# A change to a kernel

A Trainium2 kernel in raw Bass. Each change is traced through the code before it is run; then its result is given, and at the end why.

## The inputs

From the reference program:

~~~python
kernel_name = 'mk_seq_postln_d1_jaxref_r8_254fb9'
_drawn_inputs = setup_inputs
def setup_inputs(seed: int=0):
    np.random.seed(seed)
    _w = jnp.asarray
    def _L0_attn_setup():
        import jax, jax.numpy as jnp
        import numpy as np
        NUM_HEADS = 16
        HIDDEN = 128
        HEAD = HIDDEN // NUM_HEADS
        key = jax.random.key(seed)
        k1, k2 = jax.random.split(key)
        embeddings = jax.random.normal(k1, (4, 256, HIDDEN), dtype=jnp.float32)
        w_qkv = jax.random.normal(k2, (HIDDEN, 3 * HIDDEN), dtype=jnp.float32) * (1.0 / np.sqrt(HIDDEN))
        return {'embeddings': embeddings, 'w_qkv': w_qkv}
    _L0_attn_in = _L0_attn_setup()
    def _L0_ffn_setup():
        import jax, jax.numpy as jnp
        import numpy as np
        B, S, D = (2, 64, 128)
        E, K, I = (16, 8, 128)
        I_SH = 128
        ROUTE_SCALE = 2.826
        key = jax.random.key(seed)
        ks = jax.random.split(key, 8)
        s = 0.02
        return {'x': jax.random.normal(ks[0], (B, S, D), dtype=jnp.float32), 'gate_w': jax.random.normal(ks[1], (E, D), dtype=jnp.float32) * s, 'expert_bias': jnp.zeros((E,), dtype=jnp.float32), 'w_gate': jax.random.normal(ks[2], (E, I, D), dtype=jnp.float32) * s, 'w_up': jax.random.normal(ks[3], (E, I, D), dtype=jnp.float32) * s, 'w_down': jax.random.normal(ks[4], (E, D, I), dtype=jnp.float32) * s, 'shared_gate_w': jax.random.normal(ks[5], (I_SH, D), dtype=jnp.float32) * s, 'shared_up_w': jax.random.normal(ks[6], (I_SH, D), dtype=jnp.float32) * s, 'shared_down_w': jax.random.normal(ks[7], (D, I_SH), dtype=jnp.float32) * s}
    _L0_ffn_in = _L0_ffn_setup()
    _d = {'L0_attn_embeddings': _L0_attn_in['embeddings'], 'L0_attn_w_qkv': _L0_attn_in['w_qkv'], 'L0_ffn_gate_w': _L0_ffn_in['gate_w'], 'L0_ffn_expert_bias': _L0_ffn_in['expert_bias'], 'L0_ffn_w_gate': _L0_ffn_in['w_gate'], 'L0_ffn_w_up': _L0_ffn_in['w_up'], 'L0_ffn_w_down': _L0_ffn_in['w_down'], 'L0_ffn_shared_gate_w': _L0_ffn_in['shared_gate_w'], 'L0_ffn_shared_up_w': _L0_ffn_in['shared_up_w'], 'L0_ffn_shared_down_w': _L0_ffn_in['shared_down_w']}
    _x0 = _d['L0_attn_embeddings']
    _d['L0_attn_embeddings'] = jax.random.normal(jax.random.fold_in(jax.random.key(seed), 1), (8, 512, 128), dtype=_x0.dtype)
    del _x0
    return _d
def setup_inputs(seed=0):
    import zlib
    import numpy as np
    out = dict(_drawn_inputs(seed))
    spreads = {'L0_ffn_expert_bias': (0.0, 0.8)}
    factors = {'L0_ffn_gate_w': 8.0,
     'L0_ffn_w_gate': 8.0,
     'L0_ffn_w_up': 8.0,
     'L0_ffn_w_down': 8.0,
     'L0_ffn_shared_gate_w': 8.0,
     'L0_ffn_shared_up_w': 8.0,
     'L0_ffn_shared_down_w': 8.0}
    for name, (base, spread) in spreads.items():
        noise = np.random.default_rng([zlib.crc32(name.encode()), seed]).standard_normal(out[name].shape)
        drawn = base * np.exp(spread * noise) if base else spread * noise
        out[name] = jnp.asarray(drawn.astype(out[name].dtype))
    for name, factor in factors.items():
        out[name] = (out[name] * factor).astype(out[name].dtype)
    return out
~~~

## The kernel

This version passes the check below. Parts that the changes do not touch are left out, as marked.

~~~python
import math
from contextlib import ExitStack
import concourse.bass as bass
from concourse import mybir
F32 = mybir.dt.float32
F32R = mybir.dt.float32r
ALU = mybir.AluOpType
ACT = mybir.ActivationFunctionType
AX_X = mybir.AxisListType.X
P = 128
BATCHES, SEQ, HIDDEN = 8, 512, 128
HEADS, HEAD = 16, 8
TILES = SEQ // P
GROUP = 4
GROUPS = HEADS // GROUP
# ... lines 16 to 19 left out
AHEAD = 2
UNIT = TILES * GROUP
SCORES = GROUPS * UNIT
# ... lines 23 to 59 left out
def used_in(use, first, last, ahead=False):
# ... lines 61 to 72 left out
def bank_user_before(use, first, last, ahead=False):
# ... lines 74 to 87 left out
EXPERTS, TOP_K = 16, 8
NETS = EXPERTS + 1
# ... lines 90 to 94 left out
DMA = 16
ATT_SCALE = 1.0 / math.sqrt(HIDDEN)
# ... lines 97 to 104 left out
def slot_loads(g, units):
    return DMA * 2 * (units - (g == 0))
def build(nc, x, xT, w_qkv, w_unit, w_nets, w_downs, gate_wT, expert_bias, out):
# ... lines 108 to 111 left out
    out_tiles = out.rearrange("b (t p) d -> p (b t) d", p=P)
    with ExitStack() as whole:
        def keep(name, shape, dt=F32):
            return whole.enter_context(nc.sbuf_tensor(name, shape, dt))
        stream = keep("stream", [P, BATCHES * TILES, HIDDEN])
        nets_high = keep("nets_high", [P, NETS, 2, P], F32R)
        nets_low = keep("nets_low", [P, NETS, 2, P], F32R)
        nets_down = keep("nets_down", [P, NETS, P])
        downs_high = keep("downs_high", [P, SPLITS, P], F32R)
        downs_low = keep("downs_low", [P, SPLITS, P], F32R)
        ident = keep("ident", [P, P])
# ... lines 123 to 150 left out
class RouteState:
    def __init__(self, nc, ctx, combine_rows):
        def sb(name, shape, dt=F32):
            return ctx.enter_context(nc.sbuf_tensor(name, shape, dt))
        def sem(name):
            return ctx.enter_context(nc.semaphore(name))
# ... lines 157 to 161 left out
        self.stats = sb("stats", [P, 2, TILES, 6])
        self.moments = sb("moments", [P, 2, TILES, 2])
        self.shifted = sb("shifted", [P, 2, TILES])
        self.scale = sb("scale", [P, 2, TILES])
        self.table = sb("table", [P, 1])
        self.minus_half = sb("minus_half", [P, TILES])
        self.epsilon = sb("epsilon", [P, TILES])
# ... lines 169 to 189 left out
        self.moments_ready = [sem("moments_in"), sem("moments_out")]
        self.shifted_ready = [sem("shifted_in"), sem("shifted_out")]
        self.scale_ready = [sem("scale_in"), sem("scale_out")]
        self.x1_ready = sem("x1_ready")
        self.x1_kept = sem("x1_kept")
# ... lines 195 to 208 left out
class ContextState:
    def __init__(self, nc, ctx):
# ... lines 211 to 216 left out
        self.ps_turned = ctx.enter_context(nc.psum_tensor("ps_turned", [P, SEQ], F32))
        self.ps_sum = ctx.enter_context(nc.psum_tensor("ps_sum", [P, SEQ], F32))
        self.context_step = ctx.enter_context(nc.semaphore("context_step"))
        self.exp_done = ctx.enter_context(nc.semaphore("exp_done"))
# ... lines 221 to 229 left out
        self.ps_gate = [c.ps_bank[LAST_BANK["first gate", 0]], c.ps_k[1]]
        self.ps_up = [c.ps_bank[LAST_BANK["first up", 0]], c.ps_k[2], c.ps_bank[2]]
        self.ps_y = c.ps_k[0]
# ... lines 233 to 236 left out
    last = pe.matmul(dst[:], nets_high[:, s, j, :], r.x1T_high[:], start=False, stop=False)
    if with_low:
        last = pe.matmul(dst[:], nets_high[:, s, j, :], r.x1T_low[:], start=False, stop=True)
# ... lines 240 to 243 left out
        last = pe.matmul(dst[:, t * P:(t + 1) * P], c.context_T[:, odd, t * P:(t + 1) * P], ident[:],
                         start=True, stop=True)
    last.then_inc(c.turned, 1)
def stage_context(act, c, pair, src, wait_ready):
# ... lines 248 to 251 left out
    act.copy(c.context_raw[:], turned[:, :, :, 0:HEAD + 1]).then_inc(c.staged, 1)
# ... lines 253 to 257 left out
def add_context(pool, c, stream, pair, b, second, wait_added=True):
# ... lines 259 to 261 left out
    for j in range(PAIR):
        pool.tensor_tensor(c.context[:, :, j],
# ... lines 264 to 266 left out
                           ALU.mult).then_inc(c.ready, 1)
    pool.wait_ge(c.ready, PAIR * (pair + 1))
    n = PAIR * GROUP * HEAD
    cols = stream[:, bass.ds(b * TILES, TILES), second * n:(second + 1) * n]
    pool.tensor_tensor(cols, cols, c.context[:].rearrange("p t j h e -> p t (j h e)"),
                       ALU.add).then_inc(c.added, 1)
def take_moments(dve, r, tile, i):
    for t in range(TILES):
        dve.bn_stats(r.stats[:, i, t, :], tile(t))
    dve.drain()
    for t in range(TILES):
        last = dve.bn_aggr(r.moments[:, i, t, :], r.stats[:, i, t, :])
    last.then_inc(r.moments_ready[i], 1)
def take_scale(pool, r, b, i):
    pool.wait_ge(r.moments_ready[i], b + 1)
    pool.tensor_tensor(r.shifted[:, i, :], r.moments[:, i, :, 1], r.epsilon[:], ALU.add
                       ).then_inc(r.shifted_ready[i], 1)
    pool.wait_ge(r.shifted_ready[i], b + 1)
    pool.tensor_tensor(r.scale[:, i, :], r.shifted[:, i, :], r.minus_half[:], ALU.pow
                       ).then_inc(r.scale_ready[i], 1)
def normalise(dve, r, dst, tile, b, i, done):
    dve.wait_ge(r.scale_ready[i], b + 1)
    for t in range(TILES):
        last = dve.tensor_scalar(dst[:, t, :], tile(t), r.moments[:, i, t, 0:1], r.scale[:, i, t:t + 1],
                                 ALU.subtract, ALU.mult)
# ... lines 292 to 294 left out
def normalise_stream(dve, r, stream, b, first):
    if not first:
        dve.wait_ge(r.x1_turned, b)
        dve.wait_ge(r.x1_kept, b)
    normalise(dve, r, r.x1, stream_tile(stream, b), b, 0, r.x1_ready)
def keep_x1(pool, r, stream, b):
    pool.wait_ge(r.x1_ready, b + 1)
    pool.tensor_tensor(stream[:, bass.ds(b * TILES, TILES), :], r.x1[:],
                       r.ones[:].rearrange("p (t d) -> p t d", t=TILES), ALU.mult).then_inc(r.x1_kept, 1)
# ... lines 304 to 306 left out
        last = pe.transpose(dst[:, t * P:(t + 1) * P], r.x1[:, t, :], ident[:])
    last.then_inc(r.x1_turned, 1)
def copy_x1T(act, r, src, b, first):
# ... lines 310 to 313 left out
    act.copy(r.x1T[:], src[:]).then_inc(r.x1T_ready, 1)
def round_x1T(act, r):
    act.copy(r.x1T_high[:], r.x1T[:]).then_inc(r.x1T_highs, 1)
def split_x1T(dve, r, b):
    dve.wait_ge(r.x1T_highs, b + 1)
    dve.tensor_tensor(r.x1T_low[:], r.x1T[:], r.x1T_high[:].bitcast(F32), ALU.subtract
                      ).then_inc(r.x1T_split, 1)
def gate(pe, r, dst, b):
    pe.wait_ge(r.x1T_ready, b + 1)
    for t in range(TILES):
        last = pe.matmul(dst[:, t * EXPERTS:(t + 1) * EXPERTS], r.x1T[:, t * P:(t + 1) * P],
                         r.gate_w[:], start=True, stop=True)
    last.then_inc(r.gates_ready, 1)
def decay_gates(act, r, src, b):
    act.wait_ge(r.gates_ready, b + 1)
    act.activation(r.decay[:].rearrange("p t e -> p (t e)"), src[:, 0:TILES * EXPERTS], ACT.Exp,
                   scale=-1.0).then_inc(r.decayed, 1)
def select_experts(dve, r, b, part):
    if part == 0:
        dve.wait_ge(r.decayed, b + 1)
        dve.tensor_scalar(r.decay1[:], r.decay[:], 1.0, None, ALU.add)
        dve.drain()
        dve.reciprocal(r.score[:], r.decay1[:])
        dve.drain()
        dve.tensor_tensor(r.select[:], r.score[:],
                          r.bias[:].unsqueeze(1).to_broadcast([P, TILES, EXPERTS]), ALU.add)
        dve.drain()
    if part == 1:
        for t in range(TILES):
            dve.max(r.top[:, t, :], r.select[:, t, :])
        dve.drain()
        for t in range(TILES):
            dve.match_replace(r.struck[:, t, :], r.top[:, t, :], r.select[:, t, :], STRUCK)
        dve.drain()
    if part == 2:
        dve.tensor_tensor(r.chosen[:], r.struck[:], r.select[:], ALU.not_equal)
        dve.drain()
        dve.tensor_tensor(r.picked[:], r.chosen[:], r.score[:], ALU.mult)
        dve.drain()
        dve.tensor_reduce(r.total[:], r.picked[:], AX_X, ALU.add)
        dve.drain()
        dve.reciprocal(r.inverse[:], r.total[:])
        dve.drain()
        dve.scalar_tensor_tensor(out=r.combine[:], in0=r.picked[:], scalar=ROUTE_SCALE,
                                 in1=r.inverse[:].unsqueeze(2).to_broadcast([P, TILES, EXPERTS]),
                                 op0=ALU.mult, op1=ALU.mult).then_inc(r.combine_ready, 1)
def turn_combine(pe, r, ident, dst, b):
    pe.wait_ge(r.combine_ready, b + 1)
    for t in range(TILES):
        last = pe.transpose(dst[0:EXPERTS, t * P:(t + 1) * P], r.combine[:, t, :], ident[:])
    last.then_inc(r.combine_turned, 1)
def copy_combine(act, r, src, b, first):
# ... lines 366 to 369 left out
    act.copy(r.combine_T[:], src[0:EXPERTS, :]).then_inc(r.combine_copied, 1)
# ... lines 371 to 374 left out
def load_weights(sp, r, i):
    sp.dma_start(r.weights[:, 4 * i:4 * i + 4, :],
                 r.combine_rows[4 * i:4 * i + 4, :].unsqueeze(0).to_broadcast([P, 4, SEQ])
                 ).then_inc(r.weights_loaded[i], DMA)
def attention(nc, whole, r, c, f, stream, nets_high, nets_low, nets_down, downs_high, downs_low, ident, x_tiles, xT,
              w_qkv, w_unit, w_nets, w_downs, gate_wT, expert_bias, q_rows, k_rows):
    with ExitStack() as ctx:
        def sb(name, shape, dt=F32):
            return ctx.enter_context(nc.sbuf_tensor(name, shape, dt))
        def sem(name):
            return whole.enter_context(nc.semaphore(name))
        q_aug = sb("q_aug", [P, GROUPS, SEQ], F32R)
        k_aug = sb("k_aug", [P, GROUPS, SEQ], F32R)
        v_ones = sb("v_ones", [P, GROUPS, TILES, GROUP, 32])
        probs = sb("probs", [P, TILES, GROUP, SEQ])
        xT_sb = sb("xT_sb", [P, SEQ])
        w_sb = sb("w_sb", [P, 3 * HIDDEN])
        w_unit_sb = sb("w_unit_sb", [P, 2, P])
        unit_high = sb("unit_high", [P, 2, SEQ], F32R)
        unit_part = sb("unit_part", [P, 2, SEQ])
# ... lines 395 to 397 left out
        qk_raw = sb("qk_raw", [P, 2, SEQ])
        qk_high = sb("qk_high", [P, 2, SEQ], F32R)
        qk_low = sb("qk_low", [P, 2, SEQ], F32R)
# ... lines 401 to 405 left out
        ps_bank = c.ps_bank + [c.ps_turned]
# ... lines 407 to 428 left out
        stream_loaded = [sem(f"stream_loaded{part}") for part in range(GROUPS)]
# ... lines 430 to 442 left out
        slot_loaded = [sem(f"slot_loaded{g}") for g in range(GROUPS)]
# ... lines 444 to 456 left out
        def sync(sp):
            def load_xT(column):
                sp.dma_start(xT_sb[:], xT[:, bass.ds(column, SEQ)]).then_inc(xT_loaded, DMA)
            def load_slot(g):
                sp.dma_start(k_aug[:, g, :].bitcast(F32),
                             k_rows[g * GROUP:(g + 1) * GROUP].rearrange("h r s -> (h r) s")
                             ).then_inc(slot_loaded[g], DMA)
                sp.dma_start(q_aug[:, g, :].bitcast(F32),
                             q_rows[g * GROUP:(g + 1) * GROUP].rearrange("h r s -> (h r) s")
                             ).then_inc(slot_loaded[g], DMA)
# ... lines 467 to 486 left out
            def load_stream(part):
                n = BATCHES * TILES // GROUPS
                sp.dma_start(stream[:, part * n:(part + 1) * n, :], x_tiles[:, part * n:(part + 1) * n, :]
                             ).then_inc(stream_loaded[part], DMA)
            def load_consts():
                sp.dma_start(r.gate_w[:], gate_wT).then_inc(r.consts_loaded, DMA)
                sp.dma_start(r.bias[:], expert_bias.unsqueeze(0).to_broadcast([P, EXPERTS])
                             ).then_inc(r.consts_loaded, DMA)
                sp.dma_start(nets_down[:].rearrange("p n d -> p (n d)"), w_downs).then_inc(r.downs_loaded, DMA)
            def body(b, first=False, last=False):
                for g in range(GROUPS):
                    u = GROUPS * b + g
                    if g == 0 and not last:
                        column = (b + 1) * SEQ
# ... lines 501 to 504 left out
                    if not last or g == 0:
                        if not (first and g == 0):
                            sp.wait_ge(scores_k, UNIT * u)
                        if g > 0:
                            sp.wait_ge(rows_written, 6 * DMA * (b + 2))
                        load_slot((g + 3) % GROUPS)
                    if not last or g < GROUPS - 1:
                        spread_shift(u + 1, (g + 1) % GROUPS)
# ... lines 513 to 516 left out
                    if g == 0 and not last:
                        sp.wait_ge(slot_loaded[3], slot_loads(3, b + 1))
# ... lines 519 to 532 left out
            with sp.Fori(1, BATCHES - 1) as b:
                body(b)
            body(BATCHES - 1, last=True)
# ... lines 536 to 538 left out
        def gpsimd(pool):
            def place_v(u, g):
                at = V_COLUMN[g % PAIR]
                pool.tensor_tensor(v_ones[:, g, :, :, at:at + HEAD],
# ... lines 543 to 545 left out
                                   ALU.mult).then_inc(v_placed, 1)
            def split_shift(u):
                pool.wait_ge(shift_staged, u + 1)
                pool.wait_ge(shift_loaded, 2 * DMA * u)
                pool.tensor_tensor(shift[:, 0, :], shift_raw[:], r.ones[0:GROUP * TILES, 0:P], ALU.mult
                                   ).then_inc(shift_high, 1)
                pool.wait_ge(shift_high, u + 1)
                pool.tensor_tensor(shift[:, 1, :], shift_raw[:], shift[:, 0, :].bitcast(F32), ALU.subtract
                                   ).then_inc(shift_split, 1)
            def split_qk(b, i):
                pool.wait_ge(qk_staged, 2 * (b - 1) + i + 1)
                pool.wait_ge(rows_written, 6 * DMA * b)
                pool.tensor_tensor(qk_high[:, i, :], qk_raw[:, i, :], r.ones[:], ALU.mult
                                   ).then_inc(qk_highs, 1)
                pool.wait_ge(qk_highs, 2 * b + i + 1)
                pool.tensor_tensor(qk_low[:, i, :], qk_raw[:, i, :], qk_high[:, i, :].bitcast(F32), ALU.subtract
# ... lines 562 to 564 left out
            def split_net(e):
# ... lines 566 to 568 left out
                pool.tensor_tensor(high, net_raw[:], r.ones[:, 0:2 * P], ALU.mult).then_inc(net_high, 1)
                pool.wait_ge(net_high, e + 1)
                pool.tensor_tensor(low, net_raw[:], high.bitcast(F32), ALU.subtract).then_inc(net_split, 1)
                pool.wait_ge(net_split, e + 1)
            def split_downs():
                odd = nets_down[:, 1:, :].rearrange("p (j two) d -> p j two d", two=2)[:, :, 0, :]
                ones = r.ones[:, 0:P].unsqueeze(1).to_broadcast([P, SPLITS, P])
                pool.wait_ge(r.downs_loaded, DMA)
                pool.tensor_tensor(downs_high[:], odd, ones, ALU.mult).then_inc(r.downs_high_made, 1)
                pool.wait_ge(r.downs_high_made, 1)
                pool.tensor_tensor(downs_low[:], odd, downs_high[:].bitcast(F32), ALU.subtract
                                   ).then_inc(r.downs_split, 1)
            def body(b, first=False, last=False):
                for g in range(GROUPS):
                    u = GROUPS * b + g
                    if not (last and g == GROUPS - 1):
                        split_shift(u + 1)
                    if not (first and g == 0) and not (last and g > 0):
                        pool.wait_ge(context_step, 4 * u)
                        pool.wait_ge(v_staged, b + 1 if g == 0 else b + 2)
                        place_v(u + 3, (g + 3) % GROUPS)
# ... lines 590 to 592 left out
                    if last and g == 2:
                        take_scale(pool, r, 0, 0)
                        keep_x1(pool, r, stream, 0)
                    if g == 2 and not first:
                        for loaded in stream_loaded[1:]:
                            pool.wait_ge(loaded, DMA)
                        add_context(pool, c, stream, 2 * b - 1, b - 1, 1)
                    if g == 3:
                        if first:
                            pool.wait_ge(stream_loaded[0], DMA)
                        add_context(pool, c, stream, 2 * b, b, 0, not first)
# ... lines 604 to 611 left out
                    elif last and g < 2:
                        split_net(NETS - 2 + g)
                        if g == 0:
                            load_net(NETS - 1)
            pool.memset(ident[:], 0.0).then_inc(ident_zeroed, 1)
            pool.wait_ge(ident_zeroed, 1)
            pool.affine_select(out=ident[:], in_=ident[:], compare_op=ALU.not_equal, fill=1.0,
# ... lines 619 to 621 left out
            for g in range(GROUPS):
# ... lines 623 to 625 left out
            pool.memset(r.minus_half[:], -0.5).then_inc(r.consts_set, 1)
            pool.memset(r.epsilon[:], EPS).then_inc(r.consts_set, 1)
            pool.wait_ge(v_pads_set, 1 + GROUPS)
            pool.wait_ge(r.consts_set, 3)
            pool.wait_ge(v_staged, 1)
            for g in range(GROUPS):
# ... lines 632 to 634 left out
            with pool.Fori(1, BATCHES - 1) as b:
                body(b)
            body(BATCHES - 1, last=True)
        def scalar(act):
            def copy_context(pair, odd, first):
# ... lines 640 to 642 left out
                act.copy(c.context_T[:, odd, :], ps_ctx[:]).then_inc(c.copied, 1)
            def stage_shift(u, src):
                act.wait_ge(maxima_turned, u + 1)
                act.wait_ge(shift_split, u)
                act.copy(shift_raw[:], src[0:GROUP * TILES, 0:P]).then_inc(shift_staged, 1)
            def first_shift(src):
                act.wait_ge(maxima_turned, 1)
                act.copy(shift_raw[:], src[0:GROUP * TILES, 0:P]).then_inc(shift_staged, 1)
                act.copy(shift[:, 0, :], src[0:GROUP * TILES, 0:P]).then_inc(shift_high, 1)
            def stage_qk(b, i, src):
                act.wait_ge(qk_projected, 2 * b + i + 1)
                act.wait_ge(qk_split, 2 * (b - 1) + i + 1)
                act.copy(qk_raw[:, i, :], src[:]).then_inc(qk_staged, 1)
            def first_unit_high(i, src):
                act.wait_ge(unit_projected, i + 1)
                act.copy(unit_high[:, i, :], src[:]).then_inc(unit_highs, 1)
            def first_qk(i, src):
                act.wait_ge(qk_projected, i + 1)
                act.copy(qk_high[:, i, :], src[:]).then_inc(qk_highs, 1)
            def stage_v(b, src, first):
                act.wait_ge(v_projected, b + 1)
                if not first:
                    act.wait_ge(v_placed, GROUPS * b)
                act.copy(v_stage[:].rearrange("p t d -> p (t d)"), src[:]).then_inc(v_staged, 1)
            def body(b, first=False, last=False):
                for g in range(GROUPS):
                    u = GROUPS * b + g
                    for t in range(TILES):
                        for h in range(GROUP):
                            i = UNIT * g + 4 * t + h
                            if h == 0 and not (first and g == 0):
                                act.wait_ge(context_step, TILES * (u - 1) + t + 1)
                            act.wait_ge(scores_k, SCORES * b + i + 1)
                            act.activation(probs[:, t, h, :], score_slot(i, last)[:], ACT.Exp,
                                           scale=ATT_SCALE).then_inc(exp_done, 1)
# ... lines 678 to 709 left out
            with act.Fori(1, BATCHES - 1) as b:
                body(b)
            body(BATCHES - 1, last=True)
        def vector(dve):
            def take_maximum(u, b, i, parity, wait_turned):
                if wait_turned:
                    dve.wait_ge(maxima_turned, u - 1)
                dve.wait_ge(scores_q, SCORES * b + i + 1)
                h, t = q_head_tile(i)
                dve.tensor_reduce(maxima[:, parity, TILES * h + t:TILES * h + t + 1],
                                  bank("q", (i - UNIT * AHEAD) % SCORES)[:],
                                  AX_X, ALU.max).then_inc(scores_q_used, 1)
            def first_shift_low():
                dve.wait_ge(shift_high, 1)
                dve.tensor_tensor(shift[:, 1, :], shift_raw[:],
                                  shift[:, 0, :].bitcast(F32), ALU.subtract).then_inc(shift_split, 1)
            def first_qk_low(i, src):
                dve.wait_ge(qk_highs, i + 1)
                dve.tensor_tensor(qk_low[:, i, :], src[:], qk_high[:, i, :].bitcast(F32),
                                  ALU.subtract).then_inc(qk_split, 1)
            def take_row_kinds():
                dve.wait_ge(ident_set, 1)
                dve.tensor_reduce(row_kind[:], ident[:].rearrange("p (h r d) -> p r h d", h=GROUP, r=ROWS // HEAD),
                                  mybir.AxisListType.XY, ALU.add).then_inc(row_kinds, 1)
                dve.wait_ge(row_kinds, 1)
                dve.tensor_scalar(high_sign[:], row_kind[:], -2.0, 1.0, ALU.mult, ALU.add).then_inc(row_signs, 1)
                dve.memset(pad_value[:, 0:1], 0.0).then_inc(row_signs, 1)
                dve.tensor_scalar(pad_value[:, 1:2], row_kind[:, 3:4], -1.0, None, ALU.mult).then_inc(row_signs, 1)
                dve.wait_ge(row_signs, 3)
            def first_unit_rows(i, src, rows):
                low = 1 + i
                dve.wait_ge(unit_highs, i + 1)
                dve.tensor_scalar(unit_part[:, i, :], unit_high[:, i, :].bitcast(F32), high_sign[:, low:low + 1],
                                  pad_value[:, i:i + 1], ALU.mult, ALU.add).then_inc(unit_parts, 1)
                dve.wait_ge(unit_parts, i + 1)
                dve.scalar_tensor_tensor(rows[:, 0, :], src[:], row_kind[:, low:low + 1], unit_part[:, i, :],
                                         ALU.mult, ALU.add).then_inc(unit_rows, 1)
            def body(b, first=False, last=False):
                for g in range(GROUPS):
                    u = GROUPS * b + g
                    maxima_of_next = not last or g < AHEAD
                    for i in range(UNIT):
                        if maxima_of_next:
                            take_maximum(u + AHEAD, b, UNIT * (g + AHEAD) + i, g % 2, i == 0)
                        at = UNIT * g + i
                        if at == 32 and last:
                            take_moments(dve, r, stream_tile(stream, 0), 0)
                            normalise_stream(dve, r, stream, 0, True)
# ... lines 758 to 772 left out
            for u in range(AHEAD):
                for i in range(UNIT):
                    take_maximum(u, 0, UNIT * u + i, u, False)
# ... lines 776 to 780 left out
            with dve.Fori(1, BATCHES - 1) as b:
                body(b)
            body(BATCHES - 1, last=True)
        def tensor(pe):
            def score_q(i):
                g = i // UNIT
                h, t = q_head_tile(i)
                rows = slice(h * ROWS, (h + 1) * ROWS)
                return pe.matmul(bank("q", (i - UNIT * AHEAD) % SCORES)[:], q_aug[rows, g, t * P:(t + 1) * P],
                                 k_aug[rows, g, :], start=True, stop=True).then_inc(scores_q, 1)
            def score_k(i, last):
                g, t, h = i // UNIT, i // 4 % 4, i % 4
                rows = slice(h * ROWS, (h + 1) * ROWS)
                return pe.matmul(score_slot(i, last)[:], k_aug[rows, g, t * P:(t + 1) * P], q_aug[rows, g, :],
                                 start=True, stop=True).then_inc(scores_k, 1)
            def weigh_values(u, g, t, pairs_before):
                pe.wait_ge(exp_done, UNIT * u + GROUP * (t + 1))
# ... lines 798 to 807 left out
            def wait_bank(use, b, first=False, last=False, ahead=False):
                user = bank_user_before(use, first, last, ahead)
                if user is None:
                    return
                (what, n), ago = user
                b = b - ago
                if what == "q":
                    pe.wait_ge(scores_q_used, SCORES * b + n + UNIT * AHEAD + 1)
                if what == "max":
                    pe.wait_ge(shift_staged, GROUPS * b + n + 2)
                if what == "context":
                    pe.wait_ge(c.staged, 2 * b + n)
                if what == "qk":
                    pe.wait_ge(qk_staged, 2 * b + n + 1)
                if what == "v":
                    pe.wait_ge(v_staged, b + 2)
            def turn_maxima(u, parity, dst):
                pe.wait_ge(scores_q_used, UNIT * (u + 1))
                pe.transpose(dst[0:GROUP * TILES, 0:P], maxima[:, parity, :], ident[:]
                             ).then_inc(maxima_turned, 1)
            def project_qk(i, dst):
                return pe.matmul(dst[:], w_sb[:, i * HIDDEN:(i + 1) * HIDDEN], xT_sb[:], start=True, stop=True)
            def keep_busy(dst):
                project_qk(0, dst)
            def project_v(dst):
                for t in range(TILES):
                    last = pe.matmul(dst[:, t * P:(t + 1) * P], xT_sb[:, t * P:(t + 1) * P],
                                     w_sb[:, 2 * HIDDEN:3 * HIDDEN], start=True, stop=True)
                last.then_inc(v_projected, 1)
            def body(b, first=False, last=False):
                for g in range(GROUPS):
                    u = GROUPS * b + g
# ... lines 840 to 850 stand in the diff
                            pe.wait_ge(scores_q_used, UNITS * UNIT)
                        else:
                            before = slot_user_before(i, last)
# ... lines 854 to 859 stand in the diff
                            if last:
                                keep_busy(bank("qk", part))
                            else:
                                pe.wait_ge(xT_loaded, DMA * (b + 2))
                                project_qk(part, bank("qk", part)).then_inc(qk_projected, 1)
                        if i == V_AFTER:
                            wait_bank(("v", 0), b, first, last)
                            if last:
                                keep_busy(bank("v", 0))
                            else:
                                project_v(bank("v", 0))
                        if i == X1_AFTER and last:
                            pe.wait_ge(shift_staged, UNITS)
                            turn_x1(pe, r, ident, small_bank(last, "x1", 0), 0)
                        if i == CONTEXT_AFTER[0] and not first:
                            wait_bank(("context", 0), b, first, last)
                            turn_context(pe, c, ident, 2 * b - 1, 1, small_bank(last, "context", 0))
                        if i == CONTEXT_AFTER[1]:
# ... lines 878 to 881 left out
                            turn_context(pe, c, ident, 2 * b, 0, small_bank(last, "context", 1))
# ... lines 883 to 886 left out
                        if i == FIRST_GATE_AFTER and last:
                            pe.wait_ge(r.decayed, 1)
                            pe.wait_ge(r.x1T_split, 1)
                            net_products(pe, nets_high, nets_low, r, 0, 0, f.ps_gate[0]).then_inc(f.gate_ready, 1)
                        if i == LAST_COMBINE_AFTER and last:
                            pe.wait_ge(c.staged, 2 * b + 1)
                            turn_combine(pe, r, ident, small_bank(last, "combine", 0), 0)
                        if i + SCORES == WEIGH_AFTER[-1] and not first:
                            weigh_values(GROUPS * b - 1, GROUPS - 1, TILES - 1, None)
                        if last and i == SCORES - 2:
                            continue
                        if last and i == SCORES - 1:
                            weigh_values(UNITS - 1, GROUPS - 1, TILES - 2, 2 * b + 1)
                            pe.wait_ge(r.combine_copied, 1)
                            net_products(pe, nets_high, nets_low, r, 0, 1, f.ps_up[0]).then_inc(f.up_ready, 1)
                        if i in WEIGH_AFTER:
                            of, t = divmod(WEIGH_AFTER.index(i), TILES)
                            weigh_values(GROUPS * b + of, of, t, None if first and of < PAIR else 2 * b + of // PAIR)
# ... lines 905 to 920 left out
            for u in range(AHEAD):
                if u == 0:
                    pe.wait_ge(unit_rows, 2)
                else:
                    pe.wait_ge(slot_loaded[u], slot_loads(u, 1))
                for i in range(UNIT * u, UNIT * (u + 1)):
                    wait_bank(("q", i + UNIT * AHEAD), -1, ahead=True)
                    score_q(i)
                    if i == UNIT + 2:
# ... lines 930 to 932 left out
            with pe.Fori(1, BATCHES - 1) as b:
                body(b)
            body(BATCHES - 1, last=True)
            weigh_values(UNITS - 1, GROUPS - 1, TILES - 1, None)
        return Programs(sync, gpsimd, scalar, vector, tensor)
def feed_forward(nc, whole, r, c, f, stream, nets_high, nets_low, nets_down, downs_high, downs_low, ident,
                 out_tiles):
    STEPS = NETS + 1
    LAG = 4
    RING = 6
    LAST = NETS - 1
    def before(s, ring):
        n = s - ring
# ... lines 946 to 951 stand in the diff
    with ExitStack() as ctx:
        def sb(name, shape, dt=F32):
            return ctx.enter_context(nc.sbuf_tensor(name, shape, dt))
        def sem(name):
            return whole.enter_context(nc.semaphore(name))
        silu = sb("silu", [P, UP_RING, SEQ])
        gated = sb("gated", [P, UP_RING, SEQ])
        hidden = sb("hidden", [P, RING, SEQ])
        yT = sb("yT", [P, SEQ])
        y_sum = sb("y_sum", [P, TILES, HIDDEN])
        result = sb("result", [P, TILES, HIDDEN])
        hidden_high = sb("hidden_high", [P, SPLIT_RING, SEQ], F32R)
        hidden_low = sb("hidden_low", [P, SPLIT_RING, SEQ], F32R)
        ps_gate, ps_up, ps_y = f.ps_gate, f.ps_up, f.ps_y
        ps_route = c.ps_sum
        ps_out = c.ps_turned
        gate_ready, up_ready = f.gate_ready, f.up_ready
        silu_done = sem("silu_done")
        gated_done = sem("gated_done")
        hidden_done = sem("hidden_done")
# ... lines 972 to 977 stand in the diff
        result_ready = sem("result_ready")
        stored = sem("stored")
        LN_IN, TURN_X1, COPY_X1T, GATE, ROUTE, TURN_COMBINE, COPY_COMBINE = 1, 5, 5, 6, 7, 14, 14
        COPY_Y, TURN_Y, SUM_Y, LN_OUT = 3, 5, 6, 13
        def sync(sp):
            def store(b):
                tile = b * TILES if isinstance(b, int) else sp.snap(b * TILES)
                sp.wait_ge(result_ready, b + 1)
                sp.dma_start(out_tiles[:, bass.ds(tile, TILES), :], result[:]).then_inc(stored, DMA)
            def body(b, first=False, last=False):
                if not first:
                    store(b - 1)
                if not last:
                    write_combine(sp, r, b + 1)
                    for i in range(4):
                        sp.wait_ge(hidden_done, EXPERTS * b + 4 * (i + 1))
                        load_weights(sp, r, i)
            body(0, first=True)
# ... lines 996 to 1003 stand in the diff
                    if 1 <= s <= LAST:
                        e = s - 1
                        if e % 4 == 0:
                            pool.wait_ge(r.weights_loaded[e // 4], DMA * (b + 1))
                        pool.wait_ge(gated_done, NETS * b + s + 1)
                        db, n = before(s, RING)
                        if not (first and db < 0):
                            pool.wait_ge(down_done, NETS * (b + db) + n + 1)
                        pool.tensor_tensor(hidden[:, s % RING, :], gated[:, s % UP_RING, :], r.weights[:, e, :],
                                           ALU.mult).then_inc(hidden_done, 1)
                    if s == LN_IN and not last:
                        take_scale(pool, r, b + 1, 0)
                    if s == LN_IN + 2 and not last:
                        keep_x1(pool, r, stream, b + 1)
                    if s == SUM_Y + 1 and not first:
                        take_scale(pool, r, b - 1, 1)
                    if s == 3 and first:
                        add_context(pool, c, stream, 2 * BATCHES - 1, BATCHES - 1, 1)
            body(0, first=True)
# ... lines 1023 to 1030 stand in the diff
            def round_hidden(b, n, first):
                j = n // 2
                act.wait_ge(hidden_done, EXPERTS * b + n)
                if j >= SPLIT_RING:
                    act.wait_ge(down_done, NETS * b + n - 2 * SPLIT_RING + 1)
                elif not first:
                    act.wait_ge(down_done, NETS * (b - 1) + n + 2 * (SPLITS - SPLIT_RING) + 1)
                act.copy(hidden_high[:, j % SPLIT_RING, :], hidden[:, n % RING, :]).then_inc(hidden_highs, 1)
            def body(b, first=False, last=False):
                for s in range(STEPS):
                    if s <= LAST:
                        if s == 0 and first:
                            act.activation(r.table[:], r.minus_half[:, 0:1], ACT.Silu)
                        act.wait_ge(gate_ready, NETS * b + s + 1)
                        db, n = before(s, UP_RING)
                        if not (first and db < 0):
                            act.wait_ge(gated_done, NETS * (b + db) + n + 1)
                        if s == 0 and first:
                            act.wait_ge(c.context_step, TILES * UNITS)
                        act.activation(silu[:, s % UP_RING, :], ps_gate[s % 2][:], ACT.Silu).then_inc(silu_done, 1)
                        if s == 0 and first:
                            act.copy(c.context_T[:, 1, :], c.ps_sum[:]).then_inc(c.copied, 1)
                    if s == 2 and first:
                        stage_context(act, c, 2 * BATCHES - 1, c.ps_turned, True)
                    if s == STEPS - 1 and not last:
                        act.wait_ge(up_ready, NETS * (b + 1))
                        if not first:
                            act.wait_ge(stored, DMA * b)
                        round_x1T(act, r)
                    if splits(s):
                        round_hidden(b, s - 2, first)
                    if s == COPY_Y and not first:
                        copy_y(b - 1)
                    if s == COPY_X1T and not last:
                        copy_x1T(act, r, ps_route, b + 1, False)
                    if s == COPY_COMBINE and not last:
                        copy_combine(act, r, ps_route, b + 1, False)
                    if s == GATE + 1 and not last:
                        decay_gates(act, r, ps_route, b + 1)
            body(0, first=True)
# ... lines 1071 to 1077 stand in the diff
                dve.wait_ge(r.x1_kept, b + 1)
                dve.tensor_tensor(y_sum[:], ps_out[:].rearrange("p (t d) -> p t d", t=TILES),
                                  stream[:, bass.ds(b * TILES, TILES), :], ALU.add).then_inc(y_summed, 1)
                dve.drain()
                take_moments(dve, r, lambda t: y_sum[:, t, :], 1)
            def finish(b):
                normalise(dve, r, result, lambda t: y_sum[:, t, :], b, 1, result_ready)
            def split_hidden(b, n):
                j = n // 2
                dve.wait_ge(hidden_highs, SPLITS * b + j + 1)
                dve.tensor_tensor(hidden_low[:, j % SPLIT_RING, :], hidden[:, n % RING, :],
                                  hidden_high[:, j % SPLIT_RING, :].bitcast(F32), ALU.subtract
                                  ).then_inc(hidden_split, 1)
            def gate_up(b, s, first):
                dve.wait_ge(silu_done, NETS * b + s + 1)
                dve.wait_ge(up_ready, NETS * b + s + 1)
                if s == 0:
                    db, n = before(0, RING)
                    if not first:
                        dve.wait_ge(down_done, NETS * (b + db) + n + 1)
                    dst = hidden[:, 0, :]
                else:
                    db, n = before(s, UP_RING)
                    if n > 0 and not (first and db < 0):
                        dve.wait_ge(hidden_done, EXPERTS * (b + db) + n)
                    dst = gated[:, s % UP_RING, :]
                dve.tensor_tensor(dst, silu[:, s % UP_RING, :], ps_up[s % UP_RING][:], ALU.mult).then_inc(gated_done, 1)
            def body(b, first=False, last=False):
                for s in range(STEPS):
                    if s <= LAST:
                        gate_up(b, s, first)
                    if s == 2 and first:
                        invert_context(dve, c, 2 * BATCHES - 1, True)
                    if s == STEPS - 1 and not last:
# ... lines 1112 to 1114 left out
                    if s == LN_IN - 1 and not last:
                        take_moments(dve, r, stream_tile(stream, b + 1), 0)
                    if s == LN_IN + 1 and not last:
                        normalise_stream(dve, r, stream, b + 1, False)
                    if s in (ROUTE, ROUTE + 2, ROUTE + 4) and not last:
                        select_experts(dve, r, b + 1, (s - ROUTE) // 2)
                    if s == SUM_Y and not first:
                        sum_y(b - 1)
                    if s == LN_OUT and not first:
                        finish(b - 1)
            body(0, first=True)
# ... lines 1126 to 1134 stand in the diff
                    return
                if s == 0:
                    pe.wait_ge(r.x1T_highs, b + 1)
                if s in (1, 2) and first:
                    pe.wait_ge(c.exp_done, SCORES * BATCHES - (2 if s == 2 else 3))
                db, n = before(s, 2)
                if not (first and db < 0):
                    pe.wait_ge(silu_done, NETS * (b + db) + n + 1)
                def low_weights(j, dst):
                    pe.matmul(dst[:], nets_low[:, s, j, :], r.x1T_high[:], start=True, stop=False)
                def high_weights(j, dst, x, stop):
                    return pe.matmul(dst[:], nets_high[:, s, j, :], x[:], start=False, stop=stop)
                ps_g, ps_u = ps_gate[s % 2], ps_up[s % UP_RING]
# ... lines 1148 to 1152 left out
                if not (first and db < 0):
                    pe.wait_ge(gated_done, NETS * (b + db) + n + 1)
# ... lines 1155 to 1160 left out
            def down(b, n, first):
                if n == 0:
                    pe.wait_ge(gated_done, NETS * b + 1)
                    if not first:
                        pe.wait_ge(y_copied, b)
                elif n % 2 == 1:
# ... lines 1167 to 1169 left out
                    pe.matmul(ps_y[:], downs_low[:, j, :], high, start=False, stop=False)
                    pe.matmul(ps_y[:], downs_high[:, j, :], high, start=False, stop=False)
                    pe.wait_ge(hidden_split, SPLITS * b + j + 1)
                    pe.matmul(ps_y[:], downs_high[:, j, :], low, start=False, stop=False).then_inc(down_done, 1)
                    return
                else:
                    pe.wait_ge(hidden_done, EXPERTS * b + n)
                pe.matmul(ps_y[:], nets_down[:, n, :], hidden[:, n % RING, :],
                          start=n == 0, stop=n == LAST).then_inc(down_done, 1)
            def turn_y(b):
                pe.wait_ge(y_copied, b + 1)
                for t in range(TILES):
                    last = pe.transpose(ps_out[:, t * P:(t + 1) * P], yT[:, t * P:(t + 1) * P], ident[:])
                last.then_inc(y_turned, 1)
            def body(b, first=False, last=False):
                for s in range(STEPS):
                    if s <= LAST:
                        gate_up(b, s, first)
                    if s == 2 and first:
                        pe.wait_ge(c.exp_done, SCORES * BATCHES)
                        turn_context(pe, c, ident, 2 * BATCHES - 1, 1, c.ps_turned)
                    if s >= LAG:
                        down(b, s - LAG, first)
                    elif s < LAG - 1 and not first:
                        down(b - 1, s + STEPS - LAG, False)
                    if s == TURN_X1 and not last:
                        pe.wait_ge(r.combine_copied, b + 1)
                        turn_x1(pe, r, ident, ps_route, b + 1)
                    if s == TURN_Y and not first:
                        turn_y(b - 1)
                    if s == GATE and not last:
                        gate(pe, r, ps_route, b + 1)
                    if s == TURN_COMBINE and not last:
                        turn_combine(pe, r, ident, ps_route, b + 1)
            pe.wait_ge(r.downs_loaded, DMA)
            pe.wait_ge(r.downs_split, 1)
            body(0, first=True)
# ... lines 1207 to 1215 stand in the diff
    import concourse.bacc as bacc
    from concourse.bass_utils import run_bass_kernel_spmd
    def array(name):
        return np.asarray(inputs[name])
    def first_unit(w):
        rows = np.zeros((P, 2, GROUP, ROWS // HEAD, HEAD), w.dtype)
        rows[:, :, :, :SHIFT_ROW // HEAD] = w.reshape(P, 3, HEADS, 1, HEAD)[:, :2, :GROUP]
        return rows
    x = array("L0_attn_embeddings")
    gates = np.concatenate([array("L0_ffn_shared_gate_w")[None], array("L0_ffn_w_gate")]).transpose(2, 0, 1)
# ... lines 1226 to 1245 left out
~~~

## The check

Each version is built for the chip and then run in the instruction-level simulator with its race detector on. The run must end, and the outputs must be finite and agree with the reference within bounds. A version can fail by a data race, a semaphore race, a deadlock, NaN or inf, wrong values, a read of memory that it has not written, or a refusal by the build. The simulator fills memory that was never written with NaN and refuses most reads of bytes that still belong to an earlier tile. The race detector takes semaphore waits and drains, with what follows from them, as order. Queue order serves between TensorE's matmuls and transposes, except in the row-tile case below; on another engine it does not order a compute instruction's write after an earlier compute instruction's read, whatever the distance. It also counts as data races, when nothing orders them, two engines on one PSUM bank and 32-partition quadrant, reads included; two matmuls from different row tiles of one tiling mode into one bank and quadrant; and two Pool instructions in which different Q7 cores both read or both write the same 16 partitions, the cores being counted from each operand's start partition. A wait on an engine's compute instruction covers its earlier compute instructions. Most reads of SBUF or PSUM bytes last written under another tensor's name are refused, padding included.

## Change 1, to the kernel above

~~~diff
--- before.py
+++ after.py
@@ -840,11 +840,6 @@
                     maxima_of_next = not last or g < AHEAD
                     g_next = (g + AHEAD) % GROUPS
                     for i in range(UNIT * g, UNIT * (g + 1)):
-                        if maxima_of_next:
-                            if i == UNIT * g:
-                                pe.wait_ge(slot_loaded[g_next], slot_loads(g_next, b + 1 + (g + AHEAD) // GROUPS))
-                            wait_bank(("q", i), b, first, last)
-                            score_q((i + UNIT * AHEAD) % SCORES)
                         if i == UNIT * g:
                             pe.wait_ge(shift_loaded, 2 * DMA * (u + 1))
                         if last and i - TAIL - len(ps_k) in (0, 1):
@@ -854,6 +849,11 @@
                             if not first or before >= 0:
                                 pe.wait_ge(exp_done, SCORES * b + before + 1)
                         score_k(i, last)
+                        if maxima_of_next:
+                            if i == UNIT * g:
+                                pe.wait_ge(slot_loaded[g_next], slot_loads(g_next, b + 1 + (g + AHEAD) // GROUPS))
+                            wait_bank(("q", i), b, first, last)
+                            score_q((i + UNIT * AHEAD) % SCORES)
                         if i in QK_AFTER:
                             part = QK_AFTER.index(i)
                             wait_bank(("qk", part), b, first, last)
@@ -946,6 +946,10 @@
         while n < 0 and n + STEPS > LAST:
             n -= ring
         return (0, n) if n >= 0 else (-1, n + STEPS)
+    def half_tiles(half):
+        return range(TILES // 2 * half, TILES // 2 * (half + 1))
+    def half_cols(half):
+        return slice(SEQ // 2 * half, SEQ // 2 * (half + 1))
     def splits(s):
         n = s - 2
         return n > 0 and n % 2 == 1
@@ -972,6 +976,7 @@
         hidden_highs = sem("hidden_highs")
         hidden_split = sem("hidden_split")
         down_done = sem("down_done")
+        half_done = sem("half_done")
         y_copied = sem("y_copied")
         y_turned = sem("y_turned")
         y_summed = sem("y_summed")
@@ -996,8 +1001,12 @@
             with sp.Fori(1, BATCHES - 1) as b:
                 body(b)
             body(BATCHES - 1, last=True)
-            store(BATCHES - 1)
-            sp.wait_ge(stored, DMA * BATCHES)
+            for half in range(2):
+                tile = (BATCHES - 1) * TILES + TILES // 2 * half
+                sp.wait_ge(result_ready, BATCHES + half)
+                sp.dma_start(out_tiles[:, tile:tile + TILES // 2, :], result[:, TILES // 2 * half:TILES // 2 * (half + 1), :]
+                             ).then_inc(stored, DMA)
+            sp.wait_ge(stored, DMA * (BATCHES + 1))
         def gpsimd(pool):
             def body(b, first=False, last=False):
                 for s in range(STEPS):
@@ -1023,8 +1032,20 @@
             with pool.Fori(1, BATCHES - 1) as b:
                 body(b)
             body(BATCHES - 1, last=True)
-            take_scale(pool, r, BATCHES - 1, 1)
+            for half in range(2):
+                tiles = slice(TILES // 2 * half, TILES // 2 * (half + 1))
+                pool.wait_ge(r.moments_ready[1], BATCHES + half)
+                pool.tensor_tensor(r.shifted[:, 1, tiles], r.moments[:, 1, tiles, 1], r.epsilon[:, tiles], ALU.add
+                                   ).then_inc(r.shifted_ready[1], 1)
+                pool.wait_ge(r.shifted_ready[1], BATCHES + half)
+                pool.tensor_tensor(r.scale[:, 1, tiles], r.shifted[:, 1, tiles], r.minus_half[:, tiles], ALU.pow
+                                   ).then_inc(r.scale_ready[1], 1)
         def scalar(act):
+            def copy_last_y():
+                for half in range(2):
+                    cols = half_cols(half)
+                    act.wait_ge(half_done, half + 1)
+                    act.copy(yT[:, cols], ps_y[:, cols]).then_inc(y_copied, 1)
             def copy_y(b):
                 act.wait_ge(down_done, NETS * (b + 1))
                 act.copy(yT[:], ps_y[:]).then_inc(y_copied, 1)
@@ -1071,7 +1092,7 @@
             with act.Fori(1, BATCHES - 1) as b:
                 body(b)
             body(BATCHES - 1, last=True)
-            copy_y(BATCHES - 1)
+            copy_last_y()
         def vector(dve):
             def sum_y(b):
                 dve.wait_ge(y_turned, b + 1)
@@ -1126,9 +1147,27 @@
             with dve.Fori(1, BATCHES - 1) as b:
                 body(b)
             body(BATCHES - 1, last=True)
-            sum_y(BATCHES - 1)
+            dve.wait_ge(r.x1_kept, BATCHES)
+            for half in range(2):
+                tiles = half_tiles(half)
+                dve.wait_ge(y_turned, BATCHES + half)
+                for t in tiles:
+                    dve.tensor_tensor(y_sum[:, t, :], ps_out[:, t * P:(t + 1) * P],
+                                      stream[:, (BATCHES - 1) * TILES + t, :], ALU.add)
+                dve.drain()
+                for t in tiles:
+                    dve.bn_stats(r.stats[:, 1, t, :], y_sum[:, t, :])
+                dve.drain()
+                for t in tiles:
+                    last = dve.bn_aggr(r.moments[:, 1, t, :], r.stats[:, 1, t, :])
+                last.then_inc(r.moments_ready[1], 1)
             dve.wait_ge(stored, DMA * (BATCHES - 1))
-            finish(BATCHES - 1)
+            for half in range(2):
+                dve.wait_ge(r.scale_ready[1], BATCHES + half)
+                for t in half_tiles(half):
+                    last = dve.tensor_scalar(result[:, t, :], y_sum[:, t, :], r.moments[:, 1, t, 0:1],
+                                             r.scale[:, 1, t:t + 1], ALU.subtract, ALU.mult)
+                last.then_inc(result_ready, 1)
         def tensor(pe):
             def gate_up(b, s, first):
                 if s == 0 and first:
@@ -1207,9 +1246,18 @@
             with pe.Fori(1, BATCHES - 1) as b:
                 body(b)
             body(BATCHES - 1, last=True)
-            for n in range(STEPS - LAG, NETS):
+            for n in range(STEPS - LAG, LAST):
                 down(BATCHES - 1, n, False)
-            turn_y(BATCHES - 1)
+            pe.wait_ge(hidden_done, EXPERTS * BATCHES)
+            for half in range(2):
+                cols = half_cols(half)
+                pe.matmul(ps_y[:, cols], nets_down[:, LAST, :], hidden[:, LAST % RING, cols],
+                          start=False, stop=True).then_inc(half_done, 1)
+            for half in range(2):
+                pe.wait_ge(y_copied, BATCHES + half)
+                for t in half_tiles(half):
+                    last = pe.transpose(ps_out[:, t * P:(t + 1) * P], yT[:, t * P:(t + 1) * P], ident[:])
+                last.then_inc(y_turned, 1)
         return Programs(sync, gpsimd, scalar, vector, tensor)
 def kernel(**inputs):
     import numpy as np
~~~

### Trace

1. The hunks, in order.
- Attention TensorE body: the `score_q` block (waits on `slot_loaded[g_next]` and `wait_bank(("q", i))`) moves from before `score_k(i, last)` to after it. It touches the q banks, the score slots, `scores_q` and `scores_k`.
- Helpers `half_tiles` and `half_cols`: tiles 0-1 and 2-3, columns 0:256 and 256:512.
- New semaphore `half_done`.
- Sync tail: two stores of `result` halves, waiting on `result_ready` 8 and 9; the final wait is `stored` 144.
- Pool tail: `take_scale` in two halves on `shifted`, `scale`, `moments_ready[1]`, `shifted_ready[1]`, `scale_ready[1]`.
- ScalarE: `copy_last_y` copies `ps_y[:, cols]` to `yT[:, cols]` after `half_done`, incrementing `y_copied`.
- VectorE tail: the sum from `ps_out` into `y_sum`, the stats and the normalise, each in halves; the `y_summed` increment of the last batch goes.
- TensorE tail: the last down matmul is split into two column halves of `ps_y`, and the transposes into `ps_out` run in halves.

2. The attention reorder, waits. With UNIT = 16 and SCORES = 64, trip i now runs the `score_k` waits, `score_k(i)`, then the q waits and `score_q((i + 32) % 64)`. `score_k` at g reads `k_aug[rows, g]` and `q_aug[rows, g]`. Does it lose the slot wait? The moved wait is for `g_next = (g + 2) % 4`, not g. Slot g was waited for two groups earlier, or in the prologue by `pe.wait_ge(unit_rows, 2)` for slot 0 and `slot_loaded[1]` for slot 1. At b = 0, g = 2, slot 2 was waited for at i = 0, after `score_k(0)` but long before i = 32. The operands of `score_k` stay covered.

3. The attention reorder, consumers. Sync reloads slot (g + 3) % 4 after `sp.wait_ge(scores_k, UNIT * u)`. Before the change, the last `score_k` of unit u - 1 followed the last `score_q` of that unit; now one `score_q` follows it. That `score_q` reads slot (g - 1 + 2) % 4 = g + 1, and the load writes slot g + 3 = g - 1. For g = 1 the read is slot 2 and the write slot 0, so they are disjoint. `score_slot`, `bank`, `bank_user_before` and `spread_shift` are left out, so bank sharing between q scores and k scores across row tiles cannot be traced.

4. PSUM geometry of the tail. `self.ps_y = c.ps_k[0]`; its declaration is left out. The passing line `pe.matmul(ps_y[:], nets_down[:, n, :], hidden[:, n % RING, :], ...)` writes 512 fp32 columns into it in one matmul. The Trainium skill, "PSUM — Partial Sum Buffer", states that one matmul output fits one bank of 512 fp32 values, 2 KiB. So `ps_y` is a single bank, with half 0 at bytes 0-1023 and half 1 at bytes 1024-2047, on all 128 partitions. `ps_out = c.ps_turned` is `[P, SEQ]` F32, 2 KiB per partition, and holds both halves in the same way.

5. The split matmul against the ScalarE copy. TensorE issues, after `pe.wait_ge(hidden_done, EXPERTS * BATCHES)` (128):
- half 0: `pe.matmul(ps_y[:, cols], ...).then_inc(half_done, 1)` on columns 0:256, so `half_done` = 1;
- half 1: the same on columns 256:512, with no wait between, so `half_done` = 2.

ScalarE runs `act.wait_ge(half_done, half + 1)`, then `act.copy(yT[:, cols], ps_y[:, cols])`. For half 0 it waits for 1 only. Is the copy of half 0 ordered against the matmul of half 1? The copy does not wait for `half_done` 2. TensorE's first wait on the copy, `pe.wait_ge(y_copied, BATCHES + half)`, stands after both matmuls. No other ScalarE wait implies the second matmul, since its earlier waits concern increments that precede both halves. The same skill page states that two engines on one bank and quadrant collide even on disjoint columns, and that the guard goes by bank and quadrant, not by address. The ScalarE read of columns 0:256 and the TensorE write of columns 256:512 share the bank and all four quadrants with nothing ordering them. This is a PSUM bank conflict, which the check counts as a data race.

6. The transposes against the VectorE sums. TensorE waits `y_copied` ≥ 8, writes `ps_out[:, 0:128]` and `[:, 128:256]`, and raises `y_turned` to 8. It then waits `y_copied` ≥ 9 and writes columns 256:512, raising `y_turned` to 9. VectorE waits `dve.wait_ge(y_turned, BATCHES + half)` = 8 and reads `ps_out[:, t * P:(t + 1) * P]` for t = 0, 1. Does the second pair of transposes wait for those reads? Its only wait is `y_copied` 9, raised by ScalarE, which knows nothing of these VectorE reads. The VectorE reads of half 0 and the TensorE writes of half 1 meet in the bank of `ps_turned` unordered: a second conflict of the same kind, later in the tail.

7. Counts in the tail. LAST = 16, STEPS = 18, LAG = 4. `range(14, 16)` runs `down(7, 14)` and `down(7, 15)`; n = 16 is replaced by the halves. The removed `down(7, 16)` carried the wait `hidden_done` ≥ 16·7 + 16 = 128, which the new line repeats, and the last `down_done` increment (136). Its one waiter, `copy_y(7)`, is removed too. `y_copied` has 7 increments from batches 0-6, so the halves give 8 and 9, matching the waits. `y_turned`, `moments_ready[1]`, `shifted_ready[1]`, `scale_ready[1]` and `result_ready` run likewise from 7 to 8 and 9. No wait exceeds its count, so the tail cannot hang on a missing increment.

8. Accumulation. Both halves use `start=False` on a group opened by `start=n == 0` over all 512 columns, so each column gets its last addend once. `hidden[:, 16 % 6, cols]` is slot 4, written by Pool at s = 16. The values are unchanged.

9. The stores. `stored` reaches 112 after seven stores; VectorE waits `DMA * (BATCHES - 1)` = 112 before writing `result`, and the two new stores follow those writes through `result_ready`. Both increment `stored`, and the only later wait is the full 144, which needs all of both. The half 0 store reads `result[:, 0:2]` while VectorE writes `result[:, 2:4]` in SBUF, disjoint bytes.

10. Pool halves. Half 0 writes `shifted[:, 1, 0:2]` after `moments_ready[1]` 8 and reads it after `shifted_ready[1]` 8; half 1 uses columns 2:4 with value 9. All operands are SBUF and start at partition 0. The half 0 `pow` and the half 1 `add` have no wait between them, but each core keeps its own 16 partitions in both, which the check allows.

11. Weighing. The counts close, the operands are legal, and the arithmetic is the same. Two unordered pairs on one PSUM bank follow from the printed lines on every schedule, since the detector goes by semaphore order. The first met is ScalarE's copy of `ps_y[:, 0:256]` against TensorE's matmul into `ps_y[:, 256:512]`; the `ps_out` pair follows. Any fault from the attention reorder rests on lines left out, would come earlier, and would most likely also concern PSUM banks. The version should fail with a data race reported as a bank conflict in the tail.

Verdict before the run: it fails with a data race (chance of passing: 3 in 100).

### Result

The version failed with a data race.

~~~text
PsumBankConflict: PSUM bank conflict (core 0): Activation READ(ps_k0) and the earlier PE WRITE(ps_k0) both use PSUM bank 3, partitions 0-31, and nothing orders them: the earlier instruction is PE instruction #2896 and engine Activation is only synchronized with PE instructions through #2895.
Prior Instruction I-5335 :  PE Matmult out=[dt.float32@ps_k0_set+256:[[512, 128], [1, 256]]] in=[dt.float32@hidden_set+2304:[[3072, 128], [1, 256]], dt.float32@nets_down_set+2048:[[2176, 128], [1, 128]]] start_tensor_calc=False stop_tensor_calc=True tile_size=(128, 128) tile_position=(0, 0)  update:S[half_done]++1
Current Instruction I-1958 : ACT TensorCopy wait:S[half_done]>=1 out=[dt.float32@yT_set:[[512, 128], [1, 256]]] in=[dt.float32@ps_k0_set:[[512, 128], [1, 256]]]  update:S[y_copied]++1
~~~

## Trying a fix

Step 5 found it: PE #2896 is the half 1 matmul into `ps_k0` (`ps_y`), while the Activation copy's `half_done` >= 1 reaches only #2895. Waiting for 2 closes it. Step 6's `ps_out` pair can be cured by separate banks; `ps_y` is free once `y_copied` is 9.

~~~diff
--- before.py
+++ after.py
@@ -1045,5 +1045,5 @@
                 for half in range(2):
                     cols = half_cols(half)
-                    act.wait_ge(half_done, half + 1)
+                    act.wait_ge(half_done, 2)
                     act.copy(yT[:, cols], ps_y[:, cols]).then_inc(y_copied, 1)
             def copy_y(b):
@@ -1153,5 +1153,5 @@
                 dve.wait_ge(y_turned, BATCHES + half)
                 for t in tiles:
-                    dve.tensor_tensor(y_sum[:, t, :], ps_out[:, t * P:(t + 1) * P],
+                    dve.tensor_tensor(y_sum[:, t, :], (ps_out, ps_y)[half][:, t * P:(t + 1) * P],
                                       stream[:, (BATCHES - 1) * TILES + t, :], ALU.add)
                 dve.drain()
@@ -1257,5 +1257,5 @@
                 pe.wait_ge(y_copied, BATCHES + half)
                 for t in half_tiles(half):
-                    last = pe.transpose(ps_out[:, t * P:(t + 1) * P], yT[:, t * P:(t + 1) * P], ident[:])
+                    last = pe.transpose((ps_out, ps_y)[half][:, t * P:(t + 1) * P], yT[:, t * P:(t + 1) * P], ident[:])
                 last.then_inc(y_turned, 1)
         return Programs(sync, gpsimd, scalar, vector, tensor)
~~~

Both matmuls now precede either copy. The half 1 transposes overwrite `ps_y` only after `y_copied` 9, when both copies have ended, and VectorE reads that bank after `y_turned` 9. Meanwhile its half 0 reads keep `ps_out` alone. Counts and space are unchanged. The remaining risk is a fault the first one hid, such as one in the attention reorder or the left-out lines; a pass is likely. Chance of passing: 88 in 100.

The patched version stopped with an error in the simulator.

~~~text
RuntimeError: I-5335: start=False matmul into ps_k0 outside an open accumulation group in that PSUM bank (none started, already stopped, or the data belongs to another group): missing start=True?
~~~

### A second try, on top of the first

The bank conflict no longer shows: the first cause was right as far as it went, but the same split hid a second fault. The message puts it on I-5335, which the first message showed as the `half_done` matmul at `ps_k0_set+256`, so half 1. `down(b, 0, first)` opens one group over 512 columns of `ps_y`. Change 1 replaces the closing matmul by two, both with `start=False, stop=True`. Half 0 carries `stop=True` first and closes the bank's group, though it names only columns 0:256; half 1 then accumulates into a closed group. Only the last matmul may close it. `start=True` on half 1 would discard the partial sum in its columns. So `stop` must be true for half 1 alone; both copies already wait for `half_done` 2.

~~~diff
--- before.py
+++ after.py
@@ -1253,5 +1253,5 @@
                 cols = half_cols(half)
                 pe.matmul(ps_y[:, cols], nets_down[:, LAST, :], hidden[:, LAST % RING, cols],
-                          start=False, stop=True).then_inc(half_done, 1)
+                          start=False, stop=half == 1).then_inc(half_done, 1)
             for half in range(2):
                 pe.wait_ge(y_copied, BATCHES + half)
~~~

Half 0 now leaves the group open and half 1 closes it before ScalarE reads either half. Since the stop on 256 columns closed the whole bank's group, half 1's stop should release columns 0:256 as well. The transposes open their own groups, in `ps_y` only after both copies. No count changes. The risk is a per-column view of the stop, or a later hidden fault; a pass is likely. Chance of passing: 86 in 100.

The patched version passed the check.

The pass confirms the four hunks together. The run before it had the first three and lacked only the one on `stop`; none of those three was tested alone. The patched version was not run on a chip. The patch cures the fault. It gives up overlapping half 0's copy with half 1's matmul, so one full-width closing matmul would now serve as well.

Try 2's "The bank conflict no longer shows" proves little: that run stopped at the matmul for which the copy waits. The first message names the first cause, and only the pass shows that the new wait removes it.

## Why change 1 failed

The deciding rule, from the Trainium skill, "PSUM — Partial Sum Buffer", is that two engines need an order between them per bank and quadrant, even on disjoint columns. Before the change, `copy_y` waited for `down_done` 136, which covered the only closing matmul, and `sum_y` waited until all four transposes were done.

The second fault has its own rule: the simulator takes a `start=False` matmul, as this kernel issues them, only while the bank's accumulation group is open. One `stop=True` closes it on the quadrants it touches, whichever columns it names.

On a chip the two differ. The same page reports `PSUM_COLLISION`, status 1004, and mostly wrong read data where the accesses overlap. It measures no effect of the flag that marks the last matmul, so the early `stop` would not change the sums on trn2.

The trace in hindsight. Step 5 decided it. Step 4 inferred a single bank with the `ps_k` declaration left out; the message confirms bank 3.

Step 8 checked `start` and the addends but passed over `stop=True` on half 0, for which the next run refused half 1; its point about the values stands.

Step 10 is false in "no wait between them": `pool.wait_ge(r.moments_ready[1], BATCHES + half)`, value 9, stands between the two instructions, although it does not cover the `pow`.

Step 3 left bank sharing open because those lines are left out. The patched version keeps the attention reorder, and its pass clears that in the simulator only. Step 6's conflict on `ps_out` is shown by no run; the patched version puts the halves in two banks.

To carry over. When a PSUM tile of one bank is split into column halves to pipeline TensorE with a ScalarE or VectorE reader, check that the read of the first half is ordered against the write of the second, or that the halves lie in different banks. When several matmuls into one bank and the same quadrants end one accumulation group, let only the last of them carry the stop, or the simulator can refuse the later ones.
